# A change to a kernel

A Trainium2 kernel in raw Bass. Each change is traced through the code before it is run; then its result is given, and at the end why.

## The inputs

From the reference program:

~~~python
kernel_name = 'mk_decoder_preln_d4_seqx_r8_e7a077'
~~~

The reference program's inputs, by name, type and shape:

~~~text
x: float32 [8, 256, 128]
ctx_1024: float32 [8, 256, 128]
mask_Bx1xSxS2_ff0: float32 [8, 1, 256, 256]
L0_attn_w_attn: float32 [384, 128]
L0_attn_b_attn: float32 [384]
L0_attn_la_attn: float32 [32, 128]
L0_attn_lb_attn: float32 [384, 32]
L0_attn_w_proj: float32 [128, 128]
L0_attn_b_proj: float32 [128]
L0_attn_la_proj: float32 [32, 128]
L0_attn_lb_proj: float32 [128, 32]
L0_xattn_Wq: float32 [128, 128]
L0_xattn_bq: float32 [128]
L0_xattn_Wk: float32 [128, 128]
L0_xattn_bk: float32 [128]
L0_xattn_Wv: float32 [128, 128]
L0_xattn_bv: float32 [128]
L0_xattn_Wo: float32 [128, 128]
L0_xattn_bo: float32 [128]
L0_ffn_w_gate: int32 [384, 128]
L0_ffn_w_up: int32 [384, 128]
L0_ffn_w_down: int32 [128, 384]
L1_attn_Wq: float32 [128, 128]
L1_attn_Wk: float32 [128, 128]
L1_attn_Wv: float32 [128, 128]
L1_attn_Wo: float32 [128, 128]
L1_xattn_Wgq: float32 [64, 128]
L1_xattn_bgq: float32 [64]
L1_xattn_Wgk: float32 [64, 128]
L1_xattn_bgk: float32 [64]
L1_xattn_w_gate: float32 []
L1_xattn_b_gate: float32 []
L1_xattn_Wh: float32 [128, 128]
L1_xattn_bh: float32 [128]
L1_ffn_gate_w: float32 [8, 128]
L1_ffn_w1: float32 [8, 128, 512]
L1_ffn_w2: float32 [8, 512, 128]
L2_attn_Wq: float32 [128, 128]
L2_attn_Wk: float32 [128, 128]
L2_attn_Wv: float32 [128, 128]
L2_attn_Wo: float32 [128, 128]
L2_xattn_Wq: float32 [128, 128]
L2_xattn_Wk: float32 [128, 128]
L2_xattn_Wv: float32 [128, 128]
L2_ffn_gate_w: float32 [16, 128]
L2_ffn_w1: float32 [16, 128, 256]
L2_ffn_w2: float32 [16, 256, 128]
L3_xattn_wo_w: float32 [128, 128]
L3_xattn_wo_b: float32 [128]
L3_ffn_router_w: float32 [8, 128]
L3_ffn_expert_gate: float32 [8, 128, 256]
L3_ffn_expert_up: float32 [8, 128, 256]
L3_ffn_expert_down: float32 [8, 256, 128]
L3_ffn_shared_gate: float32 [128, 256]
L3_ffn_shared_up: float32 [128, 256]
L3_ffn_shared_down: float32 [256, 128]
~~~

## The kernel

This version passes the check below. Parts that the changes do not touch are left out, as marked.

~~~python
from contextlib import ExitStack
import numpy as np
import concourse.bass as bass
from concourse import mybir
F32 = mybir.dt.float32
BF16 = mybir.dt.bfloat16
I32 = mybir.dt.int32
ALU = mybir.AluOpType
ACT = mybir.ActivationFunctionType
AX = mybir.AxisListType
P = 128
B, S, D = 8, 256, 128
TPB = S // P
NT = B * TPB
H, HD = 16, 8
VW = HD + 1
BIG = -1.0e30
# ... lines 18 to 20 left out
        self.sem, self.n = sem, n
    def credit(self, eng):
        eng.sem_inc(self.sem, self.n)
    def now(self, b, k):
        return b * self.n + (self.n + k)
    def before(self, b, k):
        return b * self.n + k
class Chain:
    def __init__(self, eng, count):
        self.eng, self.count, self.k, self.b = eng, count, 0, 0
    def batch(self, b):
        self.b, self.k = b, 0
    def step(self, ins):
        ins.then_inc(self.count.sem, 1)
        self.k += 1
        self.eng.wait_ge(self.count.sem, self.count.now(self.b, self.k))
    def done(self):
        assert self.k == self.count.n, (self.k, self.count.n)
# ... lines 39 to 50 left out
class Mem:
    def __init__(self, nc, ctx):
        def sb(name, shape, dt=F32):
            return ctx.enter_context(nc.sbuf_tensor(name, shape, dt))
# ... lines 55 to 66 left out
        self.bias = sb("bias_rows", [1, 16, P])
        self.settled = ctx.enter_context(nc.semaphore("settled"))
    def settle(self, eng):
        eng.sem_inc(self.settled, 1)
def layernorm_scales(nc, mem, name, sem):
    with nc.Block() as block:
        @block.scalar
        def _(act):
            act.preload_act_table_set("natural_log_exp_and_others")
            nc.scalar.activation(mem.lnv[:], mem.mv[:, :, 1], ACT.Ln, bias=mem.eps[:]).then_inc(sem, 1)
            act.wait_ge(sem, 1)
            nc.scalar.activation(mem.rstd[:], mem.lnv[:], ACT.Exp, scale=-0.5).then_inc(sem, 1)
# ... lines 79 to 85 left out
def take_stats(nc, mem, dve, chain, b):
    for t in range(TPB):
        chain.step(nc.vector.bn_stats(mem.stats[:, t, :], mem.x[:, bass.ds(b * TPB + t, 1), :]))
        mem.settle(dve)
        chain.step(nc.vector.bn_aggr(mem.agg[:, t, :], mem.stats[:, t, :]))
        mem.settle(dve)
# ... lines 92 to 102 left out
def load_and_turn(nc, mem, w, dram):
    with ExitStack() as ctx:
        sems = ctx.enter_context(Semaphores(nc))
        def sb(name, shape, dt=F32):
            return ctx.enter_context(nc.sbuf_tensor(name, shape, dt))
# ... lines 108 to 141 left out
        def square(n):
            return dram[n]
        firsts = [(mem.x[:], dram["x"].rearrange("b (t p) d -> p (b t) d", p=P))]
        loads = [
            (w_attn[:], dram["L0_attn_w_attn"].rearrange("(j p) d -> p j d", p=P)),
            (lb_attn[:], dram["L0_attn_lb_attn"].rearrange("(j p) r -> p j r", p=P)),
            (lb_proj[:], dram["L0_attn_lb_proj"]), (la_attn[:], dram["L0_attn_la_attn"]),
            (la_proj[:], dram["L0_attn_la_proj"]),
            (mem.ctx[:], dram["ctx_1024"].rearrange("b (t p) d -> p (b t) d", p=P)),
            (ffn_int[:, 0, :], dram["L0_ffn_w_down"]),
            (ffn_int[:, 1, :].rearrange("p (j d) -> p j d", d=P), dram["L0_ffn_w_gate"].rearrange("(j p) d -> p j d", p=P)),
            (ffn_int[:, 2, :].rearrange("p (j d) -> p j d", d=P), dram["L0_ffn_w_up"].rearrange("(j p) d -> p j d", p=P)),
            (wgq[:], dram["L1_xattn_Wgq"]), (wgk[:], dram["L1_xattn_Wgk"]),
            (w["bgq"][:], dram["L1_xattn_bgq"].rearrange("(p a) -> p a", a=1)),
            (w["bgk"][:], dram["L1_xattn_bgk"].rearrange("(p a) -> p a", a=1)),
            (w["rope"][:], dram["rope"]),
            (w["w_gate"][:], dram["L1_xattn_w_gate"].rearrange("(p a) -> p a", a=1).to_broadcast([P, 1])),
            (w["b_gate"][:], dram["L1_xattn_b_gate"].rearrange("(p a) -> p a", a=1).to_broadcast([P, 1])),
        ]
        loads += [(nat[n][:], dram[n]) for n in SQUARE]
        loads += [(w[n][:], dram[n]) for n in DIRECT]
        loads += [(gate_nat[n][:], dram[n]) for n in gates]
        loads += [(mem.bias[0:1, k:k + dram[n].shape[0] // P, :],
                   dram[n].rearrange("(a j p) -> a j p", a=1, p=P)) for n, k in BIASES.items()]
# ... lines 166 to 173 stand in the diff
            @block.sync
            def _(sp):
                for dst, src in firsts:
                    sp.dma_start(dst, src).then_inc(first, 16)
                for dst, src in loads:
                    sp.dma_start(dst, src).then_inc(loaded, 16)
                for dst, src in late:
                    sp.dma_start(dst, src).then_inc(w["late"], 16)
            @block.gpsimd
            def _(pool):
                steps = Chain(pool, Count(built, 0))
                for dst in (mem.ident, mem.identb):
                    steps.step(nc.gpsimd.memset(dst[:], 0.0))
                    steps.step(nc.gpsimd.affine_select(out=dst[:], in_=dst[:], compare_op=ALU.not_equal, fill=1.0,
                                                       base=0, pattern=[[-1, P]], channel_multiplier=1))
                steps.step(nc.gpsimd.memset(w["causal"][:], 0.0))
                steps.step(nc.gpsimd.affine_select(out=w["causal"][:], in_=w["causal"][:], compare_op=ALU.is_ge,
                                                   fill=BIG, base=0, pattern=[[-1, P]], channel_multiplier=1))
                steps.step(nc.gpsimd.memset(w["strict"][:], 0.0))
                steps.step(nc.gpsimd.affine_select(out=w["strict"][:], in_=w["strict"][:], compare_op=ALU.is_gt,
                                                   fill=BIG, base=0, pattern=[[1, P]], channel_multiplier=-1))
                steps.step(nc.gpsimd.iota(w["offset"][:], pattern=[[1, P]], base=P, channel_multiplier=-1))
# ... lines 196 to 202 left out
                steps.step(nc.gpsimd.affine_select(out=tri[half:P, 1, 3 * half:S], in_=tri[half:P, 1, 3 * half:S],
                                                   compare_op=ALU.is_ge, fill=BIG, base=0, pattern=[[-1, half]],
                                                   channel_multiplier=1))
                for dst in (w["sel"][:],):
                    steps.step(nc.gpsimd.memset(dst, 0.0))
                    for off in (0, 32):
                        steps.step(nc.gpsimd.affine_select(out=dst, in_=dst, compare_op=ALU.not_equal, fill=1.0,
                                                           base=-off, pattern=[[-1, H], [0, P]], channel_multiplier=1))
                steps.step(nc.gpsimd.memset(w["rows"][:], 1.0))
                steps.step(nc.gpsimd.affine_select(out=w["rows"][:], in_=w["rows"][:], compare_op=ALU.is_ge, fill=0.0, base=0,
                                                   pattern=[[-HD, H]], channel_multiplier=1))
                steps.step(nc.gpsimd.affine_select(out=w["rows"][:], in_=w["rows"][:], compare_op=ALU.is_ge, fill=0.0,
                                                   base=HD - 1, pattern=[[HD, H]], channel_multiplier=-1))
                steps.step(nc.gpsimd.memset(w["neg_ones"][:], -1.0))
                steps.step(nc.gpsimd.memset(w["neg_tri"][:], -1.0))
                steps.step(nc.gpsimd.affine_select(out=w["neg_tri"][:], in_=w["neg_tri"][:], compare_op=ALU.is_ge,
                                                   fill=0.0, base=0, pattern=[[-1, P]], channel_multiplier=1))
                steps.step(nc.gpsimd.memset(w["ones"][:], 1.0))
                steps.step(nc.gpsimd.memset(w["earlier"][:], 1.0))
                steps.step(nc.gpsimd.affine_select(out=w["earlier"][:], in_=w["earlier"][:], compare_op=ALU.is_gt,
                                                   fill=0.0, base=0, pattern=[[1, P]], channel_multiplier=-1))
                steps.step(nc.gpsimd.memset(mem.ones_row[:], 1.0))
                steps.step(nc.gpsimd.memset(mem.eps[:], EPS))
                steps.step(nc.gpsimd.iota(w["desc_int"][:], pattern=[[-1, 16]], base=16, channel_multiplier=0))
# ... lines 227 to 251 left out
            def _(dve):
# ... lines 253 to 266 left out
                dve.wait_ge(moved_act, len(turns) // 2)
                dve.wait_ge(moved_dve, len(turns) // 2)
                for dst, src in ((w["L0_attn_w_attn"][:], lora[:, 0:3 * P]), (w["L0_attn_w_proj"][:], lora[:, 3 * P:4 * P])):
                    steps.step(nc.vector.scalar_tensor_tensor(dst, src, LORA_SCALE, dst, ALU.mult, ALU.add))
                for n in ("L2_attn_Wq", "L2_attn_Wk"):
                    a = w[n][:].rearrange("p (h d) -> p h d", d=HD)
                    r = w[n + "_rot"][:].rearrange("p (h d) -> p h d", d=HD)
                    steps.step(nc.vector.tensor_scalar(r[:, :, 0:HD // 2], a[:, :, HD // 2:HD], -1.0, None, ALU.mult))
                    steps.step(nc.vector.tensor_copy(r[:, :, HD // 2:HD], a[:, :, 0:HD // 2]))
                dve.wait_ge(built, w["built"])
                steps.step(nc.vector.tensor_copy(w["desc"][:], w["desc_int"][:]))
                steps.step(nc.vector.tensor_scalar(w["w_gate"][:], w["w_gate"][:], 0.5, None, ALU.mult))
                steps.step(nc.vector.tensor_scalar(w["b_gate"][:], w["b_gate"][:], 0.5, None, ALU.mult))
                dve.wait_ge(built, w["built"])
                steps.step(nc.vector.tensor_scalar(w["offset"][:], w["offset"][:], 3, None, ALU.bitwise_and))
# ... lines 282 to 287 stand in the diff
            (w["L3_ffn_up"][:, 8, :], dram["L3_ffn_shared_up"]),
            (w["L3_ffn_down"][:, 0:8, :, :], dram["L3_ffn_expert_down"].rearrange("e (c f) d -> f e c d", f=P)),
            (w["L3_ffn_down"][:, 8, :, :], dram["L3_ffn_shared_down"].rearrange("(c f) d -> f c d", f=P)),
    ]
    with nc.Block() as block:
        @block.sync
        def _(sp):
            for dst, src in loads:
                sp.dma_start(dst, src).then_inc(w["late"], 16)
    w["late_count"] += 16 * len(loads)
def multi_head(nc, mem, w, name, *, wq=None, wq_rot=None, wk=None, wk_rot=None, wv=None, wo, bq=None, bk=None, bv=None,
               bo=None, cross=False, lower=True, mask=None, dram_mask=None, scale=1.0, stick=False, relu=False):
    KEYS = (P, S) if lower else (S, S)
    FIRST = (0, P) if lower else (0, 0)
# ... lines 302 to 307 stand in the diff
        def sb(n, shape, dt=F32):
            return ctx.enter_context(nc.sbuf_tensor(f"{name}_{n}", shape, dt))
        def ps(n):
            return ctx.enter_context(nc.psum_tensor(f"{name}_{n}", [P, 512], F32))
        def count(n, k=1):
            return Count(sems(f"{name}_{n}"), k)
        h, hT = sb("h", [P, TPB, D]), sb("hT", [P, S])
        cT = sb("cT", [P, S]) if cross else hT
        qT = sb("qT", [P, S]) if wq is not None else hT
        kTm, kT = sb("kTm", [P, H, S]), sb("kT", [P, S])
        turned = sb("roped", [P, 4, S]) if rope else None
        v = sb("v", [P, TPB, H, VW])
        mx = sb("mx", [P, TPB, H])
        nm = w["nm"]
        probs = sb("probs", [P, RING, 2 * S])
        rec, y, yT = sb("rec", [P, TPB, H, 1]), sb("y", [P, TPB, D]), sb("yT", [P, S])
# ... lines 324 to 330 stand in the diff
        pair = psT[:, 0:S], psT[:, S:2 * S]
        scales = sems(f"{name}_scales")
        ones_set = sems(f"{name}_v_ones")
        s_h, s_hturned, s_hT, s_cT = count("h_ready"), count("h_turned"), count("hT_ready"), count("cT_ready")
        s_proj, s_q, s_k, s_v = count("projected"), count("q_ready"), count("k_ready", H), count("v_ready")
        s_score, s_max = count("scores_done", H), count("max_done", H)
        s_mturned, s_nm = count("max_turned"), count("neg_max_ready")
        s_logit, s_prob, s_pv = count("logits_done", H), count("probs_ready", H), count("pv_done", H)
# ... lines 339 to 346 stand in the diff
            if dram_mask is not None:
                @block.sync
                def _(sp):
                    s_mask.credit(sp)
                    with sp.Fori(0, B) as b:
                        sp.wait_ge(s_logit.sem, s_logit.before(b, H))
                        sp.dma_start(mrow[:], dram_mask[bass.ds(b, 1), 0, :, :].rearrange("a (t p) k -> p (a t) k", p=P)
                                     ).then_inc(s_mask.sem, 16)
            @block.gpsimd
            def _(pool):
                nc.gpsimd.memset(v[:], 1.0).then_inc(ones_set, 1)
                if cross:
                    s_cT.credit(pool)
                    with pool.Fori(0, B) as b:
                        if wk is not None:
                            pool.wait_ge(s_proj.sem, s_proj.before(b, 1))
                        else:
                            pool.wait_ge(s_k.sem, s_k.before(b, H))
                        mem.settle(pool)
                        nc.gpsimd.tensor_copy(cT[:], mem.ctxT[:, bass.ds(b * S, S)]).then_inc(s_cT.sem, 1)
# ... lines 367 to 379 stand in the diff
                    c.credit(pe)
                def project(dst, lhsT, rhs, bias):
                    last = nc.tensor.matmul(dst, lhsT, rhs, start=True, stop=bias is None)
                    if bias is not None:
                        last = nc.tensor.matmul(dst, bias[0], bias[1], start=False, stop=True)
                    return last
                def column_bias(k):
                    return None if k is None else (mem.bias[0:1, k, :], mem.ones_row[0:1, :])
                def row_bias(k):
                    return None if k is None else (mem.ones_row[0:1, 0:P], mem.bias[0:1, k, :])
                def score(g):
                    for t in range(TPB):
                        at = bank[g % RING][:, t * S:t * S + KEYS[t]]
                        masked = mask is not None or dram_mask is not None
# ... lines 394 to 397 left out
                        elif masked:
                            for j, (src, k0, k1) in enumerate(mask[t]):
                                last = nc.tensor.matmul(bank[g % RING][:, t * S + k0:t * S + k1], mem.identb[:], src,
                                                        start=False, stop=j == len(mask[t]) - 1, skip_group_check=True)
                    return last
                def logits(g):
                    for t in range(TPB):
                        n = S - FIRST[t]
                        at = bank[g % RING][:, AT[t]:AT[t] + n]
# ... lines 407 to 414 left out
                        for j, (m, one, u) in enumerate(parts):
                            q0 = AT[t] + u * P - FIRST[t]
                            last = nc.tensor.matmul(bank[g % RING][:, q0:q0 + P], m, one[:], start=False,
                                                    stop=j == len(parts) - 1, skip_group_check=True)
                    return last
                def remains(g):
                    for t in range(TPB):
                        n = S - FIRST[t]
                        at = bank[g % RING][:, AT[t]:AT[t] + n]
                        nc.tensor.matmul(at, kTm[:, g, t * P:(t + 1) * P], qT[:, FIRST[t]:S],
                                         start=True, stop=False, skip_group_check=True)
                        last = nc.tensor.matmul(at, w["neg_tri"][:], soft[:, g, AT[t]:AT[t] + n], start=False, stop=False, skip_group_check=True)
                        if t == 0:
                            nc.tensor.matmul(bank[g % RING][:, P:S], w["neg_ones"][:], soft[:, g, AT[1]:AT[1] + P],
                                             start=False, stop=False, skip_group_check=True)
                        last = nc.tensor.matmul(bank[g % RING][:, AT[t]:AT[t] + P], mem.identb[:], w["strict"][:], start=False,
                                                stop=True, skip_group_check=True)
                    return last
                def weigh(g):
                    for u in range(TPB):
                        tiles = [t for t in range(TPB) if FIRST[t] <= u * P]
                        for j, t in enumerate(tiles):
                            q0 = AT[t] + u * P - FIRST[t]
                            last = nc.tensor.matmul(O[:, u, g, :], probs[:, g % RING, q0:q0 + P], v[:, t, g, :],
                                                    start=j == 0, stop=j == len(tiles) - 1)
                    return last
                with pe.Fori(0, B) as b:
# ... lines 442 to 444 left out
                    mem.settle(pe)
# ... lines 446 to 448 left out
                    if wq is not None:
# ... lines 450 to 455 left out
                        mem.settle(pe)
# ... lines 457 to 470 left out
                    if not stick:
                        for g in range(H):
                            pe.wait_ge(s_max.sem, s_max.now(b, g - RING + 1))
                            pe.wait_ge(s_k.sem, s_k.now(b, g + 1))
                            score(g).then_inc(s_score.sem, 1)
                        pe.wait_ge(s_max.sem, s_max.now(b, H))
                        pe.wait_ge(s_hT.sem, s_hT.now(b, 1))
                        mem.settle(pe)
                        for t in range(TPB):
                            last = nc.tensor.transpose(psT[0:H, t * P:(t + 1) * P], mx[:, t, :], mem.ident[:])
                        last.then_inc(s_mturned.sem, 1)
                        pe.wait_ge(s_nm.sem, s_nm.now(b, 1))
                    else:
                        for g in range(H):
# ... lines 485 to 495 stand in the diff
                            pe.wait_ge(s_prob.sem, s_prob.now(b, g - RING + 1))
                            logits(g).then_inc(s_logit.sem, 1)
                        if g >= LAG:
                            pe.wait_ge(s_prob.sem, s_prob.now(b, g - LAG + 1))
                            mem.settle(pe)
                            weigh(g - LAG).then_inc(s_pv.sem, 1)
                    pe.wait_ge(s_y.sem, s_y.now(b, 1))
                    mem.settle(pe)
                    for t in range(TPB):
                        last = nc.tensor.transpose(psT[:, S + t * P:S + (t + 1) * P], y[:, t, :], mem.ident[:])
                    last.then_inc(s_yturned.sem, 1)
                    pe.wait_ge(s_yT.sem, s_yT.now(b, 1))
                    if wq is None:
                        pe.wait_ge(s_x.sem, s_x.before(b, 1))
                        mem.settle(pe)
                    mem.settle(pe)
                    for t in range(TPB):
                        last = project(psK[:, t * P:(t + 1) * P], yT[:, t * P:(t + 1) * P], wo, row_bias(bo))
                    last.then_inc(s_out.sem, 1)
            @block.scalar
# ... lines 516 to 521 stand in the diff
                        act.wait_ge(s_proj.sem, s_proj.before(b, 1))
                    else:
                        act.wait_ge(s_logit.sem, s_logit.before(b, H))
                    nc.scalar.copy(hT[:], pair[0]).then_inc(s_hT.sem, 1)
                    if wq is not None and not rope:
                        act.wait_ge(s_proj.sem, s_proj.now(b, 1))
                        act.wait_ge(s_logit.sem, s_logit.before(b, H))
                        if stick:
# ... lines 530 to 539 stand in the diff
                        act.wait_ge(s_pv.sem, s_pv.now(b, g - RING + 1))
                        nc.scalar.activation(probs[:, g % RING, 0:WIDTH], bank[g % RING][:, 0:WIDTH], ACT.Exp,
                                             scale=1.0 if stick else scale
                                             ).then_inc(s_prob.sem, 1)
                    act.wait_ge(s_yturned.sem, s_yturned.now(b, 1))
                    act.wait_ge(s_out.sem, s_out.before(b, 1))
                    nc.scalar.copy(yT[:], pair[1]).then_inc(s_yT.sem, 1)
            @block.vector
            def _(dve):
                for c in (s_h, s_k, s_v, s_y, s_x, chain) + ((s_z, s_min, s_soft) if stick else (s_max, s_nm)) + ((s_q,) if rope else ()):
                    c.credit(dve)
                steps = Chain(dve, chain)
                dve.wait_ge(scales, 2)
                dve.wait_ge(ones_set, 1)
                with dve.Fori(0, B) as b:
# ... lines 555 to 561 left out
                    dve.wait_ge(s_logit.sem, s_logit.before(b, H))
# ... lines 563 to 569 left out
                        nc.vector.tensor_tensor(qT[:], turned[:, 0, :], turned[:, 1, :], ALU.add).then_inc(s_q.sem, 1)
                        steps.step(nc.vector.tensor_tensor(turned[:, 2, :], turned[:, 2, :], turned[:, 3, :], ALU.add))
                        keys = turned[:, 2, :]
                    dve.wait_ge(s_pv.sem, s_pv.before(b, H))
                    source = (pair[1] if wq is not None else tile2(mem.ctx, b))
                    if wq is not None:
                        source = source.rearrange("p (t h e) -> p t h e", t=TPB, h=H)
                    else:
                        mem.settle(dve)
                        source = source.rearrange("p t (h e) -> p t h e", h=H)
                    nc.vector.tensor_copy(v[:, :, :, 0:HD], source).then_inc(s_v.sem, 1)
                    if wq is not None and not rope:
                        steps.step(nc.vector.tensor_copy(kT[:], keys))
                        keys = kT[:]
# ... lines 584 to 596 stand in the diff
                            dve.wait_ge(s_score.sem, s_score.now(b, g + 1))
                            if KEYS[0] == S:
                                last = nc.vector.tensor_reduce(mx[:, :, g:g + 1], bank[g % RING][:].rearrange("p (t k) -> p t k", t=TPB),
                                                               AX.X, ALU.max)
                            else:
                                for t in range(TPB):
                                    last = nc.vector.tensor_reduce(mx[:, t, g:g + 1], bank[g % RING][:, t * S:t * S + KEYS[t]],
                                                                   AX.X, ALU.max)
                            last.then_inc(s_max.sem, 1)
                        dve.wait_ge(s_mturned.sem, s_mturned.now(b, 1))
                        steps.step(nc.vector.tensor_scalar(nm[0:H, :], psT[0:H, 0:S], -1.0, None, ALU.mult))
                        nc.vector.scalar_tensor_tensor(nm[32:32 + H, :], psT[0:H, 0:S], -1.0, nm[0:H, :], ALU.mult,
                                                       ALU.subtract).then_inc(s_nm.sem, 1)
                    dve.wait_ge(s_pv.sem, s_pv.now(b, H))
# ... lines 611 to 628 left out
                    mem.settle(dve)
                    take_stats(nc, mem, dve, steps, b)
                    steps.done()
def single_head(nc, mem, w, name, kind):
# ... lines 633 to 635 left out
    with ExitStack() as ctx:
        sems = ctx.enter_context(Semaphores(nc))
        def sb(n, shape, dt=F32):
            return ctx.enter_context(nc.sbuf_tensor(f"{name}_{n}", shape, dt))
        def ps(n):
            return ctx.enter_context(nc.psum_tensor(f"{name}_{n}", [P, 512], F32))
        def count(n, k=1):
            return Count(sems(f"{name}_{n}"), k)
# ... lines 644 to 654 left out
        s_h, s_hturned, s_hT, s_cT, s_vc = (count(n) for n in ("h_ready", "h_turned", "hT_ready", "cT_ready", "v_copied"))
        s_proj, s_kv, s_q = count("projected"), count("v_ready"), count("qk_ready")
        s_score, s_tanh, s_neg, s_exp = count("scores_done"), count("tanh_ready"), count("neg_ready"), count("exp_ready")
        s_eturned, s_eT, s_pv = count("e_turned"), count("eT_ready"), count("pv_done")
        s_y, s_yturned, s_yT, s_out, s_x = (count(n) for n in ("y_ready", "y_turned", "yT_ready", "out_done", "x_done"))
        chain = count("dve_chain", 8 + 2 * gnosis + dilated)
        layernorm_scales(nc, mem, name, scales)
        with nc.Block() as block:
            @block.gpsimd
            def _(pool):
                if not dilated:
                    s_cT.credit(pool)
                    with pool.Fori(0, B) as b:
                        pool.wait_ge(s_score.sem, s_score.before(b, 1))
                        pool.wait_ge(s_proj.sem, s_proj.before(b, 1))
                        mem.settle(pool)
                        nc.gpsimd.tensor_copy(cT[:], mem.ctxT[:, bass.ds(b * S, S)]).then_inc(s_cT.sem, 1)
            @block.tensor
            def _(pe):
                for c in (s_hturned, s_proj, s_score, s_eturned, s_pv, s_yturned, s_out):
                    c.credit(pe)
                with pe.Fori(0, B) as b:
                    pe.wait_ge(s_h.sem, s_h.now(b, 1))
                    pe.wait_ge(s_hT.sem, s_hT.before(b, 1))
                    mem.settle(pe)
# ... lines 680 to 683 left out
                    if not dilated:
# ... lines 685 to 687 left out
                        mem.settle(pe)
# ... lines 689 to 703 left out
                    mem.settle(pe)
# ... lines 705 to 715 left out
                    if gnosis:
                        pe.wait_ge(s_tanh.sem, s_tanh.before(b, 1))
                        mem.settle(pe)
# ... lines 719 to 724 left out
                    mem.settle(pe)
# ... lines 726 to 737 left out
                    mem.settle(pe)
# ... lines 739 to 743 left out
                    if gnosis:
                        pe.wait_ge(s_y.sem, s_y.now(b, 1))
                        pe.wait_ge(s_x.sem, s_x.before(b, 1))
                        mem.settle(pe)
                        for t in range(TPB):
                            last = nc.tensor.transpose(psY[:, S + t * P:S + (t + 1) * P], y[:, t, :], mem.ident[:])
                        last.then_inc(s_yturned.sem, 1)
                        pe.wait_ge(s_yT.sem, s_yT.now(b, 1))
                        mem.settle(pe)
                        for t in range(TPB):
                            at = psY[:, t * P:(t + 1) * P]
                            nc.tensor.matmul(at, yT[:, t * P:(t + 1) * P], w["L1_xattn_Wh"][:], start=True, stop=False)
                            last = nc.tensor.matmul(at, mem.ones_row[0:1, 0:P], mem.bias[0:1, BIASES["L1_xattn_bh"], :],
                                                    start=False, stop=True)
                        last.then_inc(s_out.sem, 1)
            @block.scalar
            def _(act):
# ... lines 761 to 766 stand in the diff
                    nc.scalar.copy(hT[:], psT[:, 0:S]).then_inc(s_hT.sem, 1)
                    if gnosis:
                        act.wait_ge(s_proj.sem, s_proj.now(b, 1))
                        nc.scalar.activation(gT[:, 0, :], psQ[0:GN, 0:S], ACT.Tanh, bias=w["bgq"][:])
                        nc.scalar.activation(gT[:, 1, :], psQ[0:GN, S:2 * S], ACT.Tanh, bias=w["bgk"][:]).then_inc(s_q.sem, 1)
                        act.wait_ge(s_score.sem, s_score.now(b, 1))
                        act.wait_ge(s_neg.sem, s_neg.before(b, 1))
                        nc.scalar.activation(sig[:], psG[:].rearrange("p (t k) -> p t k", t=TPB), ACT.Tanh,
                                             bias=w["b_gate"][:], scale=w["w_gate"][:]).then_inc(s_tanh.sem, 1)
                    if causal:
                        act.wait_ge(s_proj.sem, s_proj.now(b, 1))
                        nc.scalar.copy(qT[:], psQ[:, 0:S])
                        nc.scalar.copy(kT[:], psQ[:, S:2 * S]).then_inc(s_q.sem, 1)
                    act.wait_ge(s_neg.sem, s_neg.now(b, 1))
                    act.wait_ge(s_eturned.sem, s_eturned.before(b, 1))
                    act.wait_ge(s_x.sem, s_x.before(b, 1))
                    for t in range(TPB):
                        src = mixed[:, t, 0:KEYS[t]] if gnosis else psS[:, t * S:t * S + KEYS[t]]
                        last = nc.scalar.activation(e[:, t, 0:KEYS[t]], src, ACT.Exp, bias=neg[:, t:t + 1],
# ... lines 786 to 799 left out
            def _(dve):
# ... lines 801 to 804 left out
                with dve.Fori(0, B) as b:
# ... lines 806 to 812 left out
                    if gnosis:
                        mem.settle(dve)
# ... lines 815 to 849 left out
                    mem.settle(dve)
# ... lines 851 to 854 left out
def normalize_and_turn(nc, mem, w, name, hT, h_all=None, router=None):
    with ExitStack() as ctx:
        sems = ctx.enter_context(Semaphores(nc))
        def sb(n, shape, dt=F32):
            return ctx.enter_context(nc.sbuf_tensor(f"{name}_{n}", shape, dt))
        def count(n, k=1):
            return Count(sems(f"{name}_{n}"), k)
# ... lines 862 to 865 left out
        s_h, s_turned, s_hT, s_all, s_routed, s_logits = (count(n) for n in (
            "h_ready", "h_turned", "hT_ready", "hT_kept", "routed", "logits_kept"))
        chain = count("norm_chain", 1 + (h_all is not None))
        layernorm_scales(nc, mem, name, scales)
        with nc.Block() as block:
            @block.vector
            def _(dve):
# ... lines 873 to 876 left out
                with dve.Fori(0, B) as b:
# ... lines 878 to 880 left out
                    if h_all is not None:
                        dve.wait_ge(s_h.sem, s_h.now(b, 1))
                        mem.settle(dve)
# ... lines 884 to 890 left out
            def _(pe):
                for c in (s_turned,) + ((s_routed,) if router else ()):
                    c.credit(pe)
                with pe.Fori(0, B) as b:
                    pe.wait_ge(s_h.sem, s_h.now(b, 1))
                    pe.wait_ge(s_hT.sem, s_hT.before(b, 1))
                    mem.settle(pe)
# ... lines 898 to 900 left out
                    if router:
# ... lines 902 to 904 left out
                        mem.settle(pe)
# ... lines 906 to 909 left out
            def _(act):
                for c in (s_hT, s_all):
                    c.credit(act)
                with act.Fori(0, B) as b:
# ... lines 914 to 919 left out
                    mem.settle(act)
                    nc.scalar.copy(hT[:, bass.ds(b * S, S)], part[:]).then_inc(s_all.sem, 1)
def turn_scaled(nc, mem, w, name, h_all, score, hsT):
    with ExitStack() as ctx:
        sems = ctx.enter_context(Semaphores(nc))
        def count(n, k=1):
            return Count(sems(f"{name}_{n}"), k)
        hs = ctx.enter_context(nc.sbuf_tensor(f"{name}_hs", [P, TPB, D], F32))
        psT = ctx.enter_context(nc.psum_tensor(f"{name}_psX", [P, 512], F32))
        s_hs, s_turned, s_kept = count("scaled"), count("scaled_turned"), count("scaled_kept")
        with nc.Block() as block:
# ... lines 931 to 938 left out
            def _(pe):
                s_turned.credit(pe)
                with pe.Fori(0, B) as b:
                    pe.wait_ge(s_hs.sem, s_hs.now(b, 1))
                    pe.wait_ge(s_kept.sem, s_kept.before(b, 1))
                    mem.settle(pe)
# ... lines 945 to 948 left out
            def _(act):
                s_kept.credit(act)
                with act.Fori(0, B) as b:
                    act.wait_ge(s_turned.sem, s_turned.now(b, 1))
                    mem.settle(act)
                    nc.scalar.copy(hsT[:, bass.ds(b * S, S)], psT[:, 0:S]).then_inc(s_kept.sem, 1)
def experts(nc, mem, w, name, members, func, gates=None, stats=True):
    J = len(members)
# ... lines 957 to 959 left out
    U, G = len(units), len(groups)
    glu = members[0][2] is not None
    with ExitStack() as ctx:
        sems = ctx.enter_context(Semaphores(nc))
        def sb(n, shape, dt=F32):
            return ctx.enter_context(nc.sbuf_tensor(f"{name}_{n}", shape, dt))
        def ps(n):
            return [ctx.enter_context(nc.psum_tensor(f"{name}_{n}{i}", [P, 512], F32)) for i in range(2)]
        def count(n, k=1):
            return Count(sems(f"{name}_{n}"), k)
# ... lines 970 to 974 left out
        s_up, s_act, s_hid, s_down, s_add = (count("up_done", U), count("act_done", U), count("hidden_ready", U), count("down_done", J),
                                             count("added", J))
        if not glu:
            s_hid = s_act
        chain = count("dve_chain", 5 * stats + (gates is not None))
        with nc.Block() as block:
            @block.tensor
            def _(pe):
# ... lines 983 to 985 left out
                def down(b, j):
                    pe.wait_ge(s_hid.sem, s_hid.now(b, (j + 1) * G))
                    pe.wait_ge(s_add.sem, s_add.now(b, back(j, J) + 1))
                    mem.settle(pe)
# ... lines 990 to 994 left out
                with pe.Fori(0, B) as b:
                    for u, (j, g) in enumerate(units):
                        source, w1, wup, _, _ = members[j]
                        pe.wait_ge(s_hid.sem, s_hid.now(b, back(u, U) + 1))
                        mem.settle(pe)
                        for bank, weight in ((psG, w1), (psU, wup)):
                            if weight is None:
                                continue
                            for i, c in enumerate(g):
                                last = nc.tensor.matmul(bank[u % 2][:, i * S:(i + 1) * S], weight[:, c * P:(c + 1) * P],
                                                        source[:, bass.ds(b * S, S)], start=True, stop=True)
                        last.then_inc(s_up.sem, 1)
                        if g is groups[-1] and j > 0:
                            down(b, j - 1)
                    down(b, J - 1)
# ... lines 1010 to 1015 stand in the diff
                        act.wait_ge(s_up.sem, s_up.now(b, u + 1))
                        if glu:
                            act.wait_ge(s_hid.sem, s_hid.now(b, back(u, U) + 1))
                            dst = act_out[:, u % 2, 0:n, :]
                        else:
                            act.wait_ge(s_down.sem, s_down.now(b, back(j, J) + 1))
                            dst = hid[:, j % 2, g[0]:g[0] + n, :]
                        nc.scalar.activation(dst, psG[u % 2][:, 0:n * S].rearrange("p (c s) -> p c s", c=n), func
                                             ).then_inc(s_act.sem, 1)
            @block.vector
            def _(dve):
                for c in (s_add,) + ((chain,) if chain.n else ()) + ((s_hid,) if glu else ()):
                    c.credit(dve)
                steps = Chain(dve, chain)
# ... lines 1030 to 1041 left out
                with dve.Fori(0, B) as b:
                    steps.batch(b)
                    if gates is not None:
                        dve.wait_ge(s_add.sem, s_add.before(b, J))
                        mem.settle(dve)
                        steps.step(nc.vector.tensor_copy(gate[:], tile2(gates, b)))
                    for u, (j, g) in enumerate(units):
                        n = len(g)
                        if glu:
                            dve.wait_ge(s_act.sem, s_act.now(b, u + 1))
# ... lines 1052 to 1058 left out
                    if stats:
                        dve.wait_ge(s_add.sem, s_add.now(b, J))
                        mem.settle(dve)
                        take_stats(nc, mem, dve, steps, b)
                    steps.done()
def route_expert_choice(nc, mem, w, name, logits, gates, E, keep):
    with ExitStack() as ctx:
        sems = ctx.enter_context(Semaphores(nc))
        def sb(n, shape, dt=F32):
            return ctx.enter_context(nc.sbuf_tensor(f"{name}_{n}", shape, dt))
        def sem(n):
            return sems(f"{name}_{n}")
        R = B * E
# ... lines 1072 to 1077 left out
        chain, e_done, turned, back_turned = sem("chain"), sem("exp_done"), sem("rows_turned"), sem("gates_turned")
        d = {}
        with nc.Block() as block:
# ... lines 1081 to 1105 left out
            def _(act):
                act.wait_ge(chain, 2)
                nc.scalar.activation(ex[:], ex[:], ACT.Exp).then_inc(e_done, 1)
# ... lines 1109 to 1126 left out
def route_top2(nc, mem, w, name, logits, gates, E, capacity):
    with ExitStack() as ctx:
        sems = ctx.enter_context(Semaphores(nc))
        def sb(n, shape, dt=F32):
            return ctx.enter_context(nc.sbuf_tensor(f"{name}_{n}", shape, dt))
# ... lines 1132 to 1134 left out
        probs, rest, equal, count = sb("probs", wide), sb("rest", wide), sb("equal", wide), sb("count", wide)
# ... lines 1136 to 1140 left out
        chain, e_done, ranked = sem("chain"), sem("exp_done"), sem("ranked")
        with nc.Block() as block:
            @block.scalar
            def _(act):
                nc.scalar.activation(probs[:], logits[:], ACT.Exp, scale=-1.0).then_inc(e_done, 1)
            @block.tensor
            def _(pe):
                pe.wait_ge(chain, 14)
                nc.tensor.matmul(psR[:, 0, :, :], w["earlier"][:], count[:], start=True, stop=True)
                nc.tensor.matmul(psR[:, 1, :, :], w["ones"][:], count[:], start=True, stop=True).then_inc(ranked, 1)
            @block.vector
            def _(dve):
# ... lines 1153 to 1159 left out
                steps.step(nc.vector.tensor_tensor(count[:], one[0][:], one[1][:], ALU.add))
# ... lines 1161 to 1174 left out
def route_top1(nc, mem, w, name, logits, gates, score, E):
    with ExitStack() as ctx:
        sems = ctx.enter_context(Semaphores(nc))
        def sb(n, shape, dt=F32):
            return ctx.enter_context(nc.sbuf_tensor(f"{name}_{n}", shape, dt))
# ... lines 1180 to 1182 left out
        chain, e_done = sem("chain"), sem("exp_done")
        with nc.Block() as block:
# ... lines 1185 to 1192 left out
            def _(act):
                act.wait_ge(chain, 1)
                nc.scalar.activation(score[:], top[:, :, 0], ACT.Exp, scale=-1.0).then_inc(e_done, 1)
def decoder(nc, dram, out):
    with ExitStack() as ctx:
        def sb(name, shape, dt=F32):
            return ctx.enter_context(nc.sbuf_tensor(name, shape, dt))
        mem = Mem(nc, ctx)
        w = {n: sb("wT_" + n, [P, P]) for n in SQUARE + DIRECT}
        w["L0_attn_w_attn"] = sb("wT_L0_attn", [P, 3 * P])
        w["L2_attn_Wq_rot"], w["L2_attn_Wk_rot"] = sb("wT_L2_q_rot", [P, P]), sb("wT_L2_k_rot", [P, P])
        w["L0_ffn_w_gate"], w["L0_ffn_w_up"] = sb("wT_L0_gate", [P, HID0]), sb("wT_L0_up", [P, HID0])
        w["L0_ffn_w_down"] = sb("wT_L0_down", [P, 3, P])
        w["L1_xattn_Wgq"], w["L1_xattn_Wgk"] = sb("wT_L1_gq", [P, GN]), sb("wT_L1_gk", [P, GN])
        w["bgq"], w["bgk"] = sb("bgq", [GN, 1]), sb("bgk", [GN, 1])
        w["w_gate"], w["b_gate"] = sb("w_gate", [P, 1]), sb("b_gate", [P, 1])
        w["rope"] = sb("rope_cos_sin", [P, 2, S])
        w["L1_ffn_gate_w"], w["L2_ffn_gate_w"], w["L3_ffn_router_w"] = sb("wT_r1", [P, 8]), sb("wT_r2", [P, 16]), sb("wT_r3", [P, 8])
# ... lines 1211 to 1217 stand in the diff
        w["strict"] = sb("strict", [P, P], BF16)
        w["offset"] = sb("offset", [P, P], I32)
        w["sel"], w["nm"] = sb("sel", [P, H, P], BF16), sb("neg_max", [P, S], BF16)
        w["rows"] = sb("head_rows", [P, H])
        w["neg_tri"], w["neg_ones"], w["ones"], w["earlier"] = (sb(n, [P, P]) for n in ("neg_tri", "neg_ones", "ones", "earlier"))
        w["desc"], w["desc_int"] = sb("desc", [P, 16]), sb("desc_int", [P, 16], I32)
        w["late"] = ctx.enter_context(nc.semaphore("experts_loaded"))
        load_and_turn(nc, mem, w, dram)
        causal = [[(w["causal"][:], 0, P)], [(w["causal"][:], P, S)]]
        trinity = [[(w["trinity"][:, 0, 0:P], 0, P)], [(w["trinity"][:, 1, :], 0, S)]]
        qk = float(HD) ** -0.5
        W0 = w["L0_attn_w_attn"]
        multi_head(nc, mem, w, "L0a", wq=W0[:, 0:P], wk=W0[:, P:2 * P], wv=W0[:, 2 * P:3 * P], wo=w["L0_attn_w_proj"][:],
                   bq=0, bk=1, bv=2, bo=3, mask=causal, scale=qk)
# ... lines 1232 to 1245 left out
        load_last_experts(nc, w, dram)
# ... lines 1247 to 1249 left out
        with nc.sbuf_tensor("hT2", [P, NT * P], F32) as hT, nc.sbuf_tensor("logits2", [P, NT, 16], F32) as logits, \
# ... lines 1251 to 1253 left out
            experts(nc, mem, w, "L2f", [(hT, w["L2_ffn_w1"][:, e, :], None, w["L2_ffn_w2"][:, e, :, :], e) for e in range(16)],
                    ACT.Gelu, gates)
        single_head(nc, mem, w, "L3a", "dilated")
        multi_head(nc, mem, w, "L3x", wo=w["L3_xattn_wo_w"][:], bo=9, cross=True, lower=False,
                   dram_mask=dram["mask_Bx1xSxS2_ff0"], scale=1.0, relu=True)
# ... lines 1259 to 1273 left out
_INS = ["x", "ctx_1024", "mask_Bx1xSxS2_ff0", "L0_attn_w_attn", "L0_attn_b_attn", "L0_attn_la_attn", "L0_attn_lb_attn",
# ... lines 1275 to 1279 left out
        "L2_xattn_Wq", "L2_xattn_Wk", "L2_xattn_Wv", "L2_ffn_gate_w", "L2_ffn_w1", "L2_ffn_w2", "L3_xattn_wo_w",
# ... lines 1281 to 1289 left out
def kernel(**inputs):
# ... lines 1291 to 1293 left out
    arrays, dram = {}, {}
    for name in _INS + ["rope"]:
# ... lines 1296 to 1299 left out
        dram[name] = nc.dram_tensor(f"in_{name}_dram", a.shape, mybir.dt.from_np(a.dtype), kind="ExternalInput").ap()
    out = nc.dram_tensor("out_0_dram", (B, S, D), F32, kind="ExternalOutput").ap()
    decoder(nc, dram, out)
    r = _run(nc, [arrays], core_ids=[0])
    return r.results[0]["out_0_dram"]
~~~

## The check

Each version is built for the chip and then run in the instruction-level simulator with its race detector on. The run must end, and the outputs must be finite and agree with the reference within bounds. A version can fail by a data race, a semaphore race, a deadlock, NaN or inf, wrong values, a read of memory that it has not written, or a refusal by the build. The simulator fills memory that was never written with NaN and refuses most reads of bytes that still belong to an earlier tile. The race detector takes semaphore waits and drains, with what follows from them, as order. Queue order serves between TensorE's matmuls and transposes, except in the row-tile case below; on another engine it does not order a compute instruction's write after an earlier compute instruction's read, whatever the distance. It also counts as data races, when nothing orders them, two engines on one PSUM bank and 32-partition quadrant, reads included; two matmuls from different row tiles of one tiling mode into one bank and quadrant; and two Pool instructions in which different Q7 cores both read or both write the same 16 partitions, the cores being counted from each operand's start partition. A wait on an engine's compute instruction covers its earlier compute instructions. Most reads of SBUF or PSUM bytes last written under another tensor's name are refused, padding included.

## Change 1, to the kernel above

~~~diff
--- before.py
+++ after.py
@@ -166,8 +166,6 @@
         late = [
             (w["L1_ffn_w1"], dram["L1_ffn_w1"].rearrange("e d f -> d e f")),
             (w["L1_ffn_w2"], dram["L1_ffn_w2"].rearrange("e (c f) d -> f e c d", f=P)),
-            (w["L2_ffn_w1"][:], dram["L2_ffn_w1"].rearrange("e d f -> d e f")),
-            (w["L2_ffn_w2"][:], dram["L2_ffn_w2"].rearrange("e (c f) d -> f e c d", f=P)),
         ]
         w["late_count"] = 16 * len(late)
         with nc.Block() as block:
@@ -282,6 +280,8 @@
                 steps.step(nc.vector.tensor_scalar(w["same"][:], w["offset"][:], 0.0, BIG, ALU.is_gt, ALU.mult))
 def load_last_experts(nc, w, dram):
     loads = [
+            (w["L2_ffn_w1"], dram["L2_ffn_w1"].rearrange("e d f -> d e f")),
+            (w["L2_ffn_w2"], dram["L2_ffn_w2"].rearrange("e (c f) d -> f e c d", f=P)),
             (w["L3_ffn_gate"][:, 0:8, :], dram["L3_ffn_expert_gate"].rearrange("e d f -> d e f")),
             (w["L3_ffn_gate"][:, 8, :], dram["L3_ffn_shared_gate"]),
             (w["L3_ffn_up"][:, 0:8, :], dram["L3_ffn_expert_up"].rearrange("e d f -> d e f")),
@@ -302,6 +302,7 @@
     AT = (0, S)
     WIDTH = S + S - FIRST[1]
     RING, LAG = 4, 3
+    QUADS = H // 4
     rope = wq_rot is not None
     with ExitStack() as ctx:
         sems = ctx.enter_context(Semaphores(nc))
@@ -324,7 +325,7 @@
         proj = sb("proj", [P, TPB, D]) if relu else None
         mrow = sb("mrow", [P, TPB, S]) if dram_mask is not None else None
         if stick:
-            z, soft = sb("z", [P, H, WIDTH]), sb("softplus", [P, H, WIDTH])
+            z, soft = w["scores"][:, 0:H * WIDTH].rearrange("p (h n) -> p h n", h=H), sb("softplus", [P, H, WIDTH])
         psT, psQ, psK, psO = ps("psT"), ps("psQ"), ps("psK"), ps("psO")
         bank = [ps(f"bank{i}") for i in range(RING)]
         O = psO[:, 0:TPB * H * VW].rearrange("p (t h e) -> p t h e", t=TPB, h=H)
@@ -339,8 +340,8 @@
         s_y, s_yturned, s_yT, s_out, s_x = (count("y_ready"), count("y_turned"), count("yT_ready"),
                                             count("out_done"), count("x_done"))
         s_mask = count("mask_loaded", 16)
-        s_z, s_min, s_act, s_ln = count("z_copied", H), count("z_clamped"), count("exp_done"), count("ln_done")
-        s_soft, s_cut = count("softplus_ready"), count("softplus_masked")
+        s_z, s_min, s_act, s_ln = count("z_copied", H), count("z_clamped", QUADS), count("exp_done", QUADS), count("ln_done", QUADS)
+        s_soft, s_cut = count("softplus_ready", QUADS), count("softplus_masked", QUADS)
         chain = count("dve_chain", 8 + 3 * rope + relu + (wq is not None and not rope))
         layernorm_scales(nc, mem, name, scales)
         with nc.Block() as block:
@@ -367,13 +368,14 @@
                 if stick:
                     s_cut.credit(pool)
                     with pool.Fori(0, B) as b:
-                        pool.wait_ge(s_soft.sem, s_soft.now(b, 1))
-                        mem.settle(pool)
-                        for t in range(TPB):
-                            d = soft[:, :, AT[t]:AT[t] + P]
-                            last = nc.gpsimd.affine_select(out=d, in_=d, compare_op=ALU.is_gt, fill=0.0, base=0,
-                                                           pattern=[[0, H], [1, P]], channel_multiplier=-1)
-                        last.then_inc(s_cut.sem, 1)
+                        for c in range(QUADS):
+                            pool.wait_ge(s_soft.sem, s_soft.now(b, c + 1))
+                            mem.settle(pool)
+                            for t in range(TPB):
+                                d = soft[:, 4 * c:4 * c + 4, AT[t]:AT[t] + P]
+                                last = nc.gpsimd.affine_select(out=d, in_=d, compare_op=ALU.is_gt, fill=0.0, base=0,
+                                                               pattern=[[0, 4], [1, P]], channel_multiplier=-1)
+                            last.then_inc(s_cut.sem, 1)
             @block.tensor
             def _(pe):
                 for c in (s_hturned, s_proj, s_score, s_mturned, s_logit, s_pv, s_yturned, s_out):
@@ -485,11 +487,11 @@
                             pe.wait_ge(s_z.sem, s_z.now(b, g - RING + 1))
                             pe.wait_ge(s_k.sem, s_k.now(b, g + 1))
                             logits(g).then_inc(s_logit.sem, 1)
-                        pe.wait_ge(s_cut.sem, s_cut.now(b, 1))
                     pe.wait_ge(s_v.sem, s_v.now(b, 1))
                     pe.wait_ge(s_y.sem, s_y.before(b, 1))
                     for g in range(H + LAG):
                         if g < H and stick:
+                            pe.wait_ge(s_cut.sem, s_cut.now(b, g // 4 + 1))
                             pe.wait_ge(s_prob.sem, s_prob.now(b, g - RING + 1))
                             remains(g).then_inc(s_score.sem, 1)
                         elif g < H:
@@ -516,6 +518,7 @@
             def _(act):
                 for c in (s_hT, s_yT) + (s_prob,) + ((s_act, s_ln) if stick else ()) + ((s_q,) if wq is not None and not rope else ()):
                     c.credit(act)
+                act.preload_act_table_set("natural_log_exp_and_others")
                 with act.Fori(0, B) as b:
                     act.wait_ge(s_hturned.sem, s_hturned.now(b, 1))
                     if wq is not None:
@@ -530,10 +533,12 @@
                             act.wait_ge(s_score.sem, s_score.before(b, H))
                         nc.scalar.mul(qT[:], psQ[:, 0:S], scale if stick else 1.0).then_inc(s_q.sem, 1)
                     if stick:
-                        act.wait_ge(s_min.sem, s_min.now(b, 1))
-                        nc.scalar.activation(soft[:], soft[:], ACT.Exp).then_inc(s_act.sem, 1)
-                        act.wait_ge(s_act.sem, s_act.now(b, 1))
-                        nc.scalar.activation(soft[:], soft[:], ACT.Ln, bias=1.0).then_inc(s_ln.sem, 1)
+                        for c in range(QUADS):
+                            d = soft[:, 4 * c:4 * c + 4, :]
+                            act.wait_ge(s_min.sem, s_min.now(b, c + 1))
+                            nc.scalar.activation(d, d, ACT.Exp).then_inc(s_act.sem, 1)
+                            act.wait_ge(s_act.sem, s_act.now(b, c + 1))
+                            nc.scalar.activation(d, d, ACT.Ln, bias=1.0).then_inc(s_ln.sem, 1)
                     for g in range(H):
                         done = s_score if stick else s_logit
                         act.wait_ge(done.sem, done.now(b, g + 1))
@@ -584,13 +589,18 @@
                     for g in range(H):
                         nc.vector.tensor_scalar(kTm[:, g, :], keys, w["rows"][:, g:g + 1], None, ALU.mult).then_inc(s_k.sem, 1)
                     if stick:
-                        for g in range(H):
-                            dve.wait_ge(s_logit.sem, s_logit.now(b, g + 1))
-                            nc.vector.tensor_copy(z[:, g, :], bank[g % RING][:, 0:WIDTH]).then_inc(s_z.sem, 1)
-                        dve.wait_ge(s_z.sem, s_z.now(b, H))
-                        nc.vector.tensor_scalar(soft[:], z[:], 40.0, None, ALU.min).then_inc(s_min.sem, 1)
-                        dve.wait_ge(s_ln.sem, s_ln.now(b, 1))
-                        nc.vector.tensor_tensor(soft[:], soft[:], z[:], ALU.max).then_inc(s_soft.sem, 1)
+                        for c in range(QUADS + 1):
+                            if c < QUADS:
+                                for g in range(4 * c, 4 * c + 4):
+                                    dve.wait_ge(s_logit.sem, s_logit.now(b, g + 1))
+                                    nc.vector.tensor_copy(z[:, g, :], bank[g % RING][:, 0:WIDTH]).then_inc(s_z.sem, 1)
+                                dve.wait_ge(s_z.sem, s_z.now(b, 4 * c + 4))
+                                nc.vector.tensor_scalar(soft[:, 4 * c:4 * c + 4, :], z[:, 4 * c:4 * c + 4, :], 40.0, None,
+                                                        ALU.min).then_inc(s_min.sem, 1)
+                            if c > 0:
+                                dve.wait_ge(s_ln.sem, s_ln.now(b, c))
+                                d = soft[:, 4 * c - 4:4 * c, :]
+                                nc.vector.tensor_tensor(d, d, z[:, 4 * c - 4:4 * c, :], ALU.max).then_inc(s_soft.sem, 1)
                     else:
                         dve.wait_ge(s_mturned.sem, s_mturned.before(b, 1))
                         for g in range(H):
@@ -761,6 +771,7 @@
                 mine = (s_hT, s_exp, s_eT) + ((s_q, s_tanh, s_yT) if gnosis else ()) + ((s_q,) if causal else ())
                 for c in mine:
                     c.credit(act)
+                act.preload_act_table_set("exp_and_others")
                 with act.Fori(0, B) as b:
                     act.wait_ge(s_hturned.sem, s_hturned.now(b, 1))
                     act.wait_ge(s_score.sem, s_score.before(b, 1))
@@ -1010,6 +1021,7 @@
             @block.scalar
             def _(act):
                 s_act.credit(act)
+                act.preload_act_table(func)
                 with act.Fori(0, B) as b:
                     for u, (j, g) in enumerate(units):
                         n = len(g)
@@ -1211,7 +1223,9 @@
         shared = sb("experts_L1_L3", [P, 8 * 512 + 8 * 4 * P])
         w["L1_ffn_w1"] = shared[:, 0:8 * 512].rearrange("p (e f) -> p e f", e=8)
         w["L1_ffn_w2"] = shared[:, 8 * 512:].rearrange("p (e c d) -> p e c d", e=8, c=4)
-        w["L2_ffn_w1"], w["L2_ffn_w2"] = sb("L2_w1", [P, 16, 256]), sb("L2_w2", [P, 16, 2, P])
+        w["scores"] = sb("scores_L1_experts_L2", [P, 16 * 256 + 16 * 2 * P])
+        w["L2_ffn_w1"] = w["scores"][:, 0:16 * 256].rearrange("p (e f) -> p e f", e=16)
+        w["L2_ffn_w2"] = w["scores"][:, 16 * 256:].rearrange("p (e c d) -> p e c d", e=16, c=2)
         w["L3_ffn_gate"], w["L3_ffn_up"] = (shared[:, i * 9 * 256:(i + 1) * 9 * 256].rearrange("p (e f) -> p e f", e=9) for i in range(2))
         w["L3_ffn_down"] = shared[:, 2 * 9 * 256:3 * 9 * 256].rearrange("p (e c d) -> p e c d", e=9, c=2)
         w["causal"], w["same"], w["trinity"] = sb("causal", [P, P], BF16), sb("same", [P, P], BF16), sb("trinity", [P, TPB, S], BF16)
~~~

### Trace

**Step 1. The hunks, in order.**
- `late` loses the two `L2_ffn` loads, so it holds 2 and `w["late_count"]` starts at 32.
- `load_last_experts` gains them: 8 loads instead of 6, all on `w["late"]`.
- `QUADS = H // 4` is 4.
- `z` becomes a view of `w["scores"]`; `soft` stays its own tensor.
- `s_min, s_act, s_ln, s_soft, s_cut` go from 1 to 4 counts a batch; `s_z` stays at 16.
- Pool masks `soft` per group of four heads.
- TensorE loses `pe.wait_ge(s_cut.sem, s_cut.now(b, 1))` before the second loop and gains `s_cut.now(b, g // 4 + 1)` inside it.
- ScalarE preloads a table set in `multi_head`, `single_head` and `experts`.
- ScalarE runs Exp and Ln per quad.
- VectorE interleaves z copies, the min and the max over `QUADS + 1` trips.
- `w["scores"]` replaces `L2_w1` and `L2_w2`.

**Step 2. Does the view fit, and who writes it?** For `stick` with `lower=True`, `FIRST[1]` is 128 and `WIDTH` is 384, so `z` needs 16·384 = 6144 elements. The tensor has 16·256 + 16·2·128 = 8192. The two weight views cover 0:4096 and 4096:8192, and `p (e c d)` gives 16·2·128. The new tensor has the size of the two old ones, and the separate `z` (24 KiB per partition) is gone, so space shrinks. Both uses write under one tensor name. `z[:, g, :]` is written by `tensor_copy` before the min reads it, so no byte is read unwritten.

**Step 3. Can the L2 weight load land on a live `z`?** The loads now sit in `load_last_experts`, called in `decoder` before `hT2` is allocated. That function also fills views of `shared`, the L1 expert buffer, so its place already has to follow the L1 experts. The exact calls before it are left out. The counter rises by `16 * len(loads)` = 128, to 160. The waits on `w["late"]` are in unseen lines; the printed arithmetic is consistent.

**Step 4. Semaphore arithmetic.** `now(b, k)` is `b*n + n + k`, with a credit of n. With n = 4 and b = 0, ScalarE waits for `s_min` at 5, 6, 7, 8, and the min increments the credited 4 to 5, 6, 7, 8. Exp raises `s_act` to `c + 5`, and `s_act.now(b, c + 1)` waits for that. At b = 7 the last value is 7·4 + 4 + 4 = 36, which is credit 4 plus 32 increments. Pool increments `s_cut` once per quad, on the second `affine_select`, and a wait on it covers the first one.

**Step 5. Is the `soft` chain ordered within a quad?** VectorE min on quad c, `s_min`; ScalarE Exp, own wait on `s_act`, Ln, `s_ln`; VectorE `dve.wait_ge(s_ln.sem, s_ln.now(b, c))` before the max on quad c−1, `s_soft`; Pool select, `s_cut`; TensorE `remains`. Each link has its wait. The two selects touch columns 0:128 and 256:384, which are disjoint. `remains(g)` reads only head g, which belongs to quad `g // 4`.

**Step 6. `z` and `soft` across batches.** The copy to `z` in batch b+1 overwrites bytes the max read in batch b. VectorE queue order does not serve there, but `dve.wait_ge(s_pv.sem, s_pv.now(b, H))` follows, and `s_pv` rests on `s_cut` and hence on the last `s_soft`. The same wait covers TensorE's reads of `soft`. That closes it.

**Step 7. Deadlock.** VectorE trip c = 1 copies heads 4..7 before waiting for `s_ln` of quad 0. `logits(4..7)` need `s_z` 1..4, already given. ScalarE needs `s_min` of quad 0, given in trip 0. Trip 4 only waits for the last Ln. TensorE can then reach `remains(0)`. No cycle appears.

**Step 8. What did the removed wait also order?** `remains(g)` writes `bank[g % RING]` with `start=True`. The previous user of `bank[0]` is `logits(12)`, read by `nc.vector.tensor_copy(z[:, 12, :], bank[0][:, 0:WIDTH])`. Before the change, `s_cut.now(b, 1)` followed the single max, hence the single min, hence `dve.wait_ge(s_z.sem, s_z.now(b, H))`: all sixteen copies were finished. That one wait freed all four banks.

Now take b = 0. The gates in front of `remains(0)` include:
- `s_z.now(b, g - RING + 1)` from `logits(15)`: k = 12, so copies of heads 0..11 are finished;
- `s_v.now(b, 1)`: the copy to `v`, issued before any z copy;
- `s_y.before(b, 1)`: the earlier batch;
- `s_cut.now(b, 1)`: quad 0 masked;
- `s_prob.now(b, -3)`: an earlier batch's value or the credit.

**Step 9. How far does `s_cut` quad 0 reach on VectorE?** Its `s_soft` increment comes from the max in trip c = 1. VectorE order there is: copies 4..7, min of quad 1, wait for `s_ln` 1, max of quad 0. Copies 8..11 are trip 2 and copies 12..15 are trip 3, both later in the queue. So the increment says nothing of copy 12.

Can another gate reach copies 12..15? For g = 0..3, `s_prob.now(b, g - 3)` is at most `now(b, 0)`, which the current batch does not have to raise. For g = 4 the wait is `s_prob` 1; ScalarE's probability loop follows all four Ln calls, so it implies `s_min` 4 and all copies. The hole is therefore `remains(0)` to `remains(3)`, against VectorE copies of heads 12, 13, 14 and 15.

**Step 10. Does it bite in time?** `logits(15)` may issue once copy 11 is complete. At that point copy 12 is starting on `bank[0]`. Quad 0 was masked around trips 1 and 2, or soon after. TensorE may then write `bank[0]`, same partitions, while VectorE reads it, and `remains(3)` may overwrite `bank[3]` before copy 15. The Trainium skill's PSUM page says TensorE writing while VectorE reads one bank and quadrant raises a collision and spoils the data. Whatever the timing, no semaphore path orders the pairs, and every batch of the stick layer meets it.

**Step 11. Remaining places.** The table preloads touch no data; `exp_and_others` holds both exp and tanh per the Trainium skill's ScalarE page. Whether `preload_act_table(func)` accepts the function is not settled by the printed lines, though its sibling call is in use. The experts' operands index a view in place of a tensor, as `L1_ffn_w1` does.

**Step 12. Weighing.** The expected failure is an unordered TensorE write against VectorE's PSUM reads on all four banks, present on every schedule in the happens-before sense. Wrong values would only be a consequence, and nothing printed suggests a refusal by the build. The forecast is a data race.

Verdict before the run: it fails with a data race (chance of passing: 5 in 100).

### Result

The version failed with a data race.

~~~text
PsumBankConflict: PSUM bank conflict (core 0): DVE READ(L1a_bank0) and the earlier PE WRITE(L1a_bank0) both use PSUM bank 4, partitions 0-31, and nothing orders them: the earlier instruction is PE instruction #3951 and engine DVE is only synchronized with PE instructions through #3938.
Prior Instruction I-2586 :  PE Matmult out=[dt.float32@L1a_bank0_set+256:[[512, 128], [1, 128]]] in=[dt.bfloat16@strict_set:[[128, 128], [1, 128]], dt.bfloat16@identb_set:[[128, 128], [1, 128]]] start_tensor_calc=False stop_tensor_calc=True tile_size=(128, 128) tile_position=(0, 0)  update:S[L1a_scores_done]++1
Current Instruction I-3108 : DVE TensorCopy wait:S[L1a_logits_done]>=R[DVE_tmp_3105] out=[dt.float32@scores_L1_experts_L2_set+4608:[[8192, 128], [1, 384]]] in=[dt.float32@L1a_bank0_set:[[512, 128], [1, 384]]]  update:S[L1a_z_copied]++1
~~~

## Trying a fix

Steps 8 and 9 found it: I-2586 (PE #3951) is the `strict` matmul of `remains(0)` at `AT[1]` = 256; I-3108 copies head 4608/384 = 12. DVE knows PE only through #3938. Each `remains(g)` needs its bank's last `s_z` count before it.

~~~diff
--- before.py
+++ after.py
@@ -492,4 +492,5 @@
                     for g in range(H + LAG):
                         if g < H and stick:
+                            pe.wait_ge(s_z.sem, s_z.now(b, min(H, H - RING + g + 1)))
                             pe.wait_ge(s_cut.sem, s_cut.now(b, g // 4 + 1))
                             pe.wait_ge(s_prob.sem, s_prob.now(b, g - RING + 1))
~~~

`remains(0)` to `remains(3)` now wait for 13 to 16 copies, so each bank has been read out before it is overwritten; later heads ask for 16. No cycle appears: all `logits` are issued earlier, and the copies need only those and the Ln calls of earlier quads. No count or space changes. The remaining risk is a fault hidden later, likely in the unseen waits around the moved L2 weight loads. Chance of passing: 86 in 100.

The patched version passed the check.

The run confirms that the added `s_z` wait closes the reported race and that no other fault shows in the simulator; the patched version was not run on a chip. The patch cures the fault. From head 4 on, the `s_prob` wait already implies all sixteen copies, so the new wait adds no order there. It gives up starting `remains(0)` before head 12 is copied; the per-quad split stays.

## Why change 1 failed

The deciding rule, that two engines on one PSUM bank and quadrant must be ordered, comes from the check and the PSUM page of the Trainium skill. Before the change, the wait on the whole masked `soft` also freed the banks, because the single min came after `dve.wait_ge(s_z.sem, s_z.now(b, H))`. A chip could get wrong values: the copy could read overwritten scores, or collide, which the page says spoils data; not run on a chip.

The trace in hindsight. Steps 8 and 9 decided it.

Step 10 is false in "At that point copy 12 is starting on `bank[0]`": after copy 11 VectorE still runs the min of quad 2, waits for `s_ln` and runs the max of quad 1. That gap lets the write come before the read, as in the message.



Step 3 rested on left-out calls and step 11 left `preload_act_table(func)` open. The patched version passes with both unchanged, which settles them for the build and the simulator only.

To carry over. When one whole-batch wait is split into per-group waits, list every buffer the old wait also freed; here the first write to each reused PSUM bank had to be ordered after the copy that empties it.
